# A change to a kernel

A Trainium2 kernel in raw Bass. Each change is traced through the code before it is run; then its result is given, and at the end why.

## The inputs

From the reference program:

~~~python
kernel_name = 'mk_gnn_preln_d2_gnn_r32_9eaa1b'
~~~

The reference program's inputs, by name, type and shape:

~~~text
x: float32 [50000, 128]
src: int32 [25000]
dst: int32 [25000]
edge_weight: float32 [25000]
L0_gnn_W1: float32 [257, 128]
L0_gnn_b1: float32 [128]
L0_gnn_W2: float32 [128, 128]
L0_gnn_b2: float32 [128]
L0_gnn_U1: float32 [256, 128]
L0_gnn_c1: float32 [128]
L0_gnn_U2: float32 [128, 128]
L0_gnn_c2: float32 [128]
L1_gnn_W: float32 [128, 128]
L1_gnn_bias: float32 [128]
L1_gnn_gamma: float32 [128]
L1_gnn_beta: float32 [128]
~~~

## The kernel

This version passes the check below. Parts that the changes do not touch are left out, as marked.

~~~python
from contextlib import ExitStack
import concourse.bass as bass
from concourse import mybir
F32 = mybir.dt.float32
BF16 = mybir.dt.bfloat16
I32 = mybir.dt.int32
ALU = mybir.AluOpType
ACT = mybir.ActivationFunctionType
AXIS_X, AXIS_C = mybir.AxisListType.X, mybir.AxisListType.C
P = 128
D = 128
J = 4
G = P * J
LN_EPS = 1e-5
BN_EPS = 1e-5
SLOPE = 0.01
XW = D + 3
MEAN, SCALE, DINV = D, D + 1, D + 2
RESTART = 1e30
def gnn_kernel(nc, x, src, dst, w, W1, b1, W2, b2, U1, c1, U2, c2, W, bias, gamma, beta, out):
    N = x.shape[0]
    E = src.shape[0]
    EG = -(-E // G)
    ET = EG * J
    NG = -(-N // G)
    LAST_BASE = N - G
    DOUBLE = ((NG - 1) * G - LAST_BASE) // J
    assert NG == 2 * EG and EG % 2 == 1 and ((NG - 1) * G - LAST_BASE) % J == 0
    EC = 2 * P
    EQ = EG * G // EC
    EFULL = E // EC
    EREST = E - EFULL * EC
    assert EQ == EFULL + 1 and EREST > 1
    KEPT = 9
    NOWHERE = 2 * N
    SORT_C = 28
    SORT_W = EG * G // SORT_C
    sorted_d = [nc.dram_tensor(n, (E, 1), dt, kind="Internal").ap()
                for n, dt in (("src_s", I32), ("dst_s", I32), ("w_s", F32))]
    key_d = nc.dram_tensor("key_d", (EG * G, 1), F32, kind="Internal").ap()
    rank_d = nc.dram_tensor("rank_d", (EG * G, 1), F32, kind="Internal").ap()
    x1_d = nc.dram_tensor("x1_d", (N, XW), F32, kind="Internal").ap()
    xe_d = nc.dram_tensor("xe_d", (EG * P, J * XW), F32, kind="Internal").ap()
    act_d = nc.dram_tensor("act_d", (NG * P, G), F32, kind="Internal").ap()
    acte_d = nc.dram_tensor("acte_d", (EG * P, G), F32, kind="Internal").ap()
    pen_d = nc.dram_tensor("pen_d", (EG, G), F32, kind="Internal").ap()
    keep_d = nc.dram_tensor("keep_d", (EG, G), F32, kind="Internal").ap()
    share_d = nc.dram_tensor("share_d", (EG, G), F32, kind="Internal").ap()
    w_d = nc.dram_tensor("w_d", (EQ, 9, EC), BF16, kind="Internal").ap()
    def rows(table, t, width):
        if isinstance(t, int):
            base = min(t * G, LAST_BASE)
            part = table[base:base + G, 0:width]
        else:
            part = table[bass.ds(t * G, G), 0:width]
        return part.rearrange("(p j) f -> p (j f)", j=J)
    def block_rows(table, t):
        return table[bass.ds(t * P, P), :] if not isinstance(t, int) else table[t * P:(t + 1) * P, :]
    def cols(t, n):
        return bass.ds(t * n, n) if not isinstance(t, int) else slice(t * n, (t + 1) * n)
    ctx = ExitStack()
    with ctx:
        def sb(name, shape, dt=F32):
            return ctx.enter_context(nc.sbuf_tensor(name, shape, dt))
        def sem(name):
            return ctx.enter_context(nc.semaphore(name))
        def sems(name, n=2):
            return [sem(f"{name}{k}") for k in range(n)]
        ident = sb("ident", [P, P])
        ones_row = sb("ones_row", [1, P])
        w1a, w1b, w2 = sb("w1a", [P, D]), sb("w1b", [P, D]), sb("w2", [P, D])
        u1a, u1b, u2, wg = sb("u1a", [P, D]), sb("u1b", [P, D]), sb("u2", [P, D]), sb("wg", [P, D])
        w1w = sb("w1w", [1, D])
        w1w_parts = [sb(f"w1w_part{n}", [1, D], BF16) for n in range(3)]
        w1w9 = sb("w1w9", [9, D], BF16)
        b1c, b2c, c1c, biasc = sb("b1c", [P, 1]), sb("b2c", [P, 1]), sb("c1c", [P, 1]), sb("biasc", [P, 1])
        gammac, betac = sb("gammac", [P, 1]), sb("betac", [P, 1])
        eps_col, one_col = sb("eps_col", [P, 1]), sb("one_col", [P, 1])
        c2_row = sb("c2_row", [1, G])
        c2_parts = [sb(f"c2_part{n}", [1, G], BF16) for n in range(3)]
        c2_three = sb("c2_three", [3, G], BF16)
        ones_bf = sb("ones_bf", [3, P], BF16)
        src_t, dst_t, put_t = sb("src_t", [P, ET], I32), sb("dst_t", [P, ET], I32), sb("put_t", [P, ET], I32)
        late_t = sb("late_t", [P, ET], I32)
        count_t, dinv_t = sb("count_t", [P, ET]), sb("dinv_t", [P, ET])
        stats = sb("stats", [P, NG + EG, 6])
        def ring(name, shape, n=2, dt=F32):
            return [sb(f"{name}{k}", shape, dt) for k in range(n)]
        xg = ring("xg", [P, 2 * J * XW], 4)
        hg = ring("hg", [P, G])
        hs, hd = ring("hs", [P, G]), ring("hd", [P, G], 4)
        ze, ms = ring("ze", [P, G]), ring("ms", [P, G])
        scan = ring("scan", [P, G])
        keepb = ring("keepb", [P, G], 4)
        wrow = ring("wrow", [9, G], 2, BF16)
        zr = ring("zr", [P, G])
        xe = ring("xe", [P, J * XW], 4)
        get_idx = ring("get_idx", [P, 2 * J], 4, I32)
        put_idx = ring("put_idx", [P, J], 4, I32)
        xn = ring("xn", [P, G], 8)
        hn = ring("hn", [P, G], 4)
        tn = ring("tn", [P, G])
        zn = ring("zn", [P, G], 4)
        x1n = ring("x1n", [P, J * XW], 4)
        st0, mv0, sd0, rs0 = (ring(n, [P, 16] + w_) for n, w_ in (("st0", [6]), ("mv0", [2]), ("sd0", []), ("rs0", [])))
        nb0 = ring("nb0", [P, 3 * J])
        st1, sd1, rs1 = (ring(n, [P, 12] + w_) for n, w_ in (("st1", [6]), ("sd1", []), ("rs1", [])))
        bank = [ctx.enter_context(nc.psum_tensor(f"bank{k}", [P, 512], F32)) for k in range(8)]
        any_late = sb("any_late", [1, 1], I32)
        setup_ctx = ExitStack()
        def tmp(name, shape, dt=F32):
            return setup_ctx.enter_context(nc.sbuf_tensor(name, shape, dt))
        def tmp_ring(name, shape, n=2, dt=F32):
            return [tmp(f"{name}{k}", shape, dt) for k in range(n)]
        dst_a, prev_a, next_a, src_a = (tmp(n, [P, EC], I32) for n in ("dst_a", "prev_a", "next_a", "src_a"))
        w_a = tmp("w_a", [P, EC])
        pen_a, keep_a, local_a, allkeep_a, count_a, put_a = (
            tmp(n, [P, EC]) for n in ("pen_a", "keep_a", "local_a", "allkeep_a", "count_a", "put_a"))
        srcf_a, dstf_a, same_a = tmp("srcf_a", [P, EC]), tmp("dstf_a", [P, EC]), tmp("same_a", [P, EC])
        ones_a, zeros_a = tmp("ones_a", [P, EC]), tmp("zeros_a", [P, EC])
        ends_r = tmp("ends_r", [1, 2 * EQ])
        carry_r = tmp("carry_r", [1, EQ + 1])
        carry_c = tmp("carry_c", [P, 1])
        share_a, deg_a = tmp("share_a", [P, EC]), tmp("deg_a", [P, EC])
        rest_row = tmp_ring("rest_row", [1, G])
        rest_a = tmp_ring("rest_a", [P, EC])
        w_parts = tmp_ring("w_part", [P, EC], 3, BF16)
        place_i = tmp("place_i", [P, SORT_W], I32)
        place_f, bkey, hit, hits = (tmp(n, [P, SORT_W]) for n in ("place_f", "bkey", "hit", "hits"))
        edge_i, edge_f, key_c, rank_c = (tmp("edge_i", [P, 1], I32), tmp("edge_f", [P, 1]),
                                          tmp("key_c", [P, 1]), tmp("rank_c", [P, 1]))
        key_t = tmp("key_t", [P, ET])
        rank_r, rank_i = tmp("rank_r", [1, SORT_W]), tmp("rank_i", [P, 1], I32)
        own = [tmp(f"own{n}", [P, 1], dt) for n, dt in enumerate((I32, I32, F32))]
        key_a, misorder_a = tmp("key_a", [P, EC]), tmp("misorder_a", [P, EC])
        misorders_f, misorders = tmp("misorders_f", [1, 1]), tmp("misorders", [1, 1], I32)
        s_order = sem("s_order")
        s_seen = sem("s_seen")
        s_sort = sem("s_sort")
        s_sorted = sem("s_sorted")
        s_blank = sem("s_blank")
        s_fill = sem("s_fill")
        s_weights = sem("s_weights")
        s_edges = sem("s_edges")
        bound_i, bound_f = tmp("bound_i", [P, 1], I32), tmp("bound_f", [P, 1])
        above_a, late_a, now_a = (tmp(n, [P, EC]) for n in ("above_a", "late_a", "now_a"))
        s_bound = sem("s_bound")
        s_late = sem("s_late")
        islate_a = tmp("islate_a", [P, EC])
        lates_r, upto_r = tmp("lates_r", [1, EC]), tmp("upto_r", [1, EC])
        s_flag = sem("s_flag")
        s_split = sem("s_split")
        s_deg = sem("s_deg")
        s_id = sem("s_id")
        s_arr = sem("s_arr")
        s_ends = sem("s_ends")
        s_carry = sem("s_carry")
        s_tr = sem("s_tr")
        s_tv = sem("s_tv")
        s_dv = sem("s_dv")
        s_masks = sem("s_masks")
        def col(v):
            return v.rearrange("(p o) -> p o", o=1)
        weight_loads = [
            (w1a[:, :], W1[0:D, :]), (w1b[:, :], W1[D:2 * D, :]), (w1w[:, :], W1[2 * D:2 * D + 1, :]),
            (w2[:, :], W2[:, :]), (u1a[:, :], U1[0:D, :]), (u1b[:, :], U1[D:2 * D, :]),
            (u2[:, :], U2[:, :]), (wg[:, :], W[:, :]),
            (b1c[:, :], col(b1)), (b2c[:, :], col(b2)), (c1c[:, :], col(c1)), (biasc[:, :], col(bias)),
            (gammac[:, :], col(gamma)), (betac[:, :], col(beta)),
        ] + [(c2_row[:, j * D:(j + 1) * D], c2.rearrange("(o f) -> o f", o=1)) for j in range(J)]
        N_WEIGHTS = len(weight_loads)
        s_held = sem("s_held")
        def wait(eng, signal, value):
            if not isinstance(value, int) or value > 0:
                eng.wait_ge(signal, value)
        def hold(eng, signal, value):
            if not isinstance(value, int) or value > 0:
                eng.wait_ge(signal, value)
                eng.sem_inc(s_held, 1)
        def steps(eng, n, step, first=8, last=1):
            assert first % 4 == 0 and (n - last) % 4 == 0
            for i in range(first):
                step(i, i % 4, i // 4)
            with eng.Fori(first // 4, (n - last) // 4) as h:
                for k in range(4):
                    step(4 * h + k, k, h)
            for i in range(n - last, n):
                step(i, i % 4, i // 4)
        def back(n, i, k, h):
            return i - n, (k - n) % 4, h + (k - n) // 4
        def there(i):
            return not isinstance(i, int) or 0 <= i < EG
        def fill2(k, h):
            return 2 * h + k // 2
        def by_tile(tile, width):
            return tile[:, :].rearrange("p (j a) -> p j a", a=width)
        a_get = sems("a_get", 4)
        a_gi = sem("a_gi")
        a_tr = sem("a_tr")
        a_ge = sem("a_ge")
        def gather(g, i, k, h):
            hold(g, a_tr, i - 3)
            hold(g, a_ge, i - 3)
            g.tensor_copy(get_idx[k][:, 0:J], src_t[:, cols(i, J)]).then_inc(a_gi, 1)
            g.tensor_copy(get_idx[k][:, J:2 * J], dst_t[:, cols(i, J)]).then_inc(a_gi, 1)
            hold(g, a_gi, 2 * i + 2)
            for j in range(2 * J):
                g.indirect_dma_start(
                    out=xg[k][:, j * D:(j + 1) * D], out_offset=None, in_=x[:, :],
                    in_offset=bass.IndirectOffsetOnAxis(ap=get_idx[k][:, j:j + 1], axis=0),
                    bounds_check=N - 1, oob_is_err=False).then_inc(a_get[k], 16)
        def flat(v, a, b):
            return v[a:b].rearrange("(q c) -> q c", c=EC)
        def line(v, a, b):
            return v[a:b].rearrange("(q c) -> q c", q=1)
        def load_edges(eng, tile, v, signal):
            eng.dma_start(tile[0:EFULL, :], flat(v, 0, EFULL * EC)).then_inc(signal, 16)
            eng.dma_start(tile[EFULL:EQ, 0:EREST], line(v, EFULL * EC, E)).then_inc(signal, 16)
        def load_before(eng, v, signal):
            full = EFULL * EC
            eng.dma_start(prev_a[0:1, 1:EC], line(v, 0, EC - 1)).then_inc(signal, 16)
            eng.dma_start(prev_a[1:EFULL, :], flat(v, EC - 1, full - 1)).then_inc(signal, 16)
            eng.dma_start(prev_a[EFULL:EQ, 0:EREST], line(v, full - 1, E - 1)).then_inc(signal, 16)
        def sort_edges(g):
            count = [0]
            def step(instruction):
                count[0] += 1
                instruction.then_inc(s_sort, 1)
                g.wait_ge(s_sort, count[0])
            step(g.iota(place_i[:, :], pattern=[[1, SORT_W]], base=0, channel_multiplier=0))
            step(g.tensor_copy(place_f[:, :], place_i[:, :]))
            step(g.iota(edge_i[:, :], pattern=[[0, 1]], base=0, channel_multiplier=1))
            step(g.tensor_scalar(key_a[0:EQ, :], dst_a[0:EQ, :], 2.0, None, ALU.mult))
            g.dma_start(key_d.rearrange("(q c) o -> q (c o)", c=EC), key_a[0:EQ, :]).then_inc(s_seen, 16)
            hold(g, s_seen, 16 * 6)
            with g.Fori(0, ET) as t:
                g.dma_start(key_t[:, bass.ds(t, 1)], key_d[bass.ds(t * P, P), :]).then_inc(s_seen, 16)
                hold(g, s_seen, 16 * t + 16 * 7)
            BEFORE = 16 * (6 + ET)
            STEPS, DMAS = 4 + 6 * ET, 16 * 2
            with g.Fori(0, SORT_C) as c:
                steps0, dmas0 = c * STEPS + count[0], c * DMAS + BEFORE
                chunk = key_d[bass.ds(c * SORT_W, SORT_W), :].rearrange("(q e) o -> q (e o)", q=1)
                g.dma_start(bkey[:, :], chunk.to_broadcast([P, SORT_W])).then_inc(s_seen, 16)
                g.memset(hits[:, :], 0.0).then_inc(s_sort, 1)
                g.tensor_copy(edge_f[:, :], edge_i[:, :]).then_inc(s_sort, 1)
                hold(g, s_sort, steps0 + 2)
                hold(g, s_seen, dmas0 + 16)
                with g.Fori(0, ET) as t:
                    first = steps0 + 6 * t + 3
                    g.tensor_copy(key_c[:, :], key_t[:, bass.ds(t, 1)]).then_inc(s_sort, 1)
                    hold(g, s_sort, first)
                    g.tensor_scalar(hit[:, :], place_f[:, :], edge_f[:, :], key_c[:, :],
                                    ALU.is_le, ALU.add).then_inc(s_sort, 1)
                    hold(g, s_sort, first + 1)
                    g.tensor_tensor(hit[:, :], hit[:, :], bkey[:, :], ALU.subtract).then_inc(s_sort, 1)
                    hold(g, s_sort, first + 2)
                    g.tensor_scalar(hit[:, :], hit[:, :], 0.0, None, ALU.is_le).then_inc(s_sort, 1)
                    hold(g, s_sort, first + 3)
                    g.tensor_tensor(hits[:, :], hits[:, :], hit[:, :], ALU.add).then_inc(s_sort, 1)
                    g.tensor_scalar(edge_f[:, :], edge_f[:, :], float(P), None, ALU.add).then_inc(s_sort, 1)
                    hold(g, s_sort, first + 5)
                g.tensor_reduce(rank_r[:, :], hits[:, :], AXIS_C, ALU.add).then_inc(s_sort, 1)
                g.tensor_scalar(place_f[:, :], place_f[:, :], float(SORT_W), None, ALU.add).then_inc(s_sort, 1)
                hold(g, s_sort, steps0 + STEPS)
                g.dma_start(rank_d[bass.ds(c * SORT_W, SORT_W), :].rearrange("(q e) o -> q (e o)", q=1),
                            rank_r[:, :]).then_inc(s_seen, 16)
                hold(g, s_seen, dmas0 + DMAS)
            steps1, dmas1 = count[0] + SORT_C * STEPS, BEFORE + SORT_C * DMAS
            def tile(t, n):
                at = bass.ds(t * P, n) if not isinstance(t, int) else slice(t * P, t * P + n)
                for to, of in zip(own, (src, dst, w)):
                    g.dma_start(to[0:n, :], of[at].rearrange("(p o) -> p o", o=1)).then_inc(s_seen, 16)
                g.dma_start(rank_c[0:n, :], rank_d[at, :]).then_inc(s_seen, 16)
                hold(g, s_seen, dmas1 + 16 * 7 * t + 16 * 4)
                g.tensor_copy(rank_i[0:n, :], rank_c[0:n, :]).then_inc(s_sort, 1)
                hold(g, s_sort, steps1 + t + 1)
                for to, of in zip(sorted_d, own):
                    g.indirect_dma_start(
                        out=to[:, :], in_=of[0:n, :],
                        out_offset=bass.IndirectOffsetOnAxis(ap=rank_i[0:n, 0:1], axis=0),
                        in_offset=None, bounds_check=E - 1, oob_is_err=False).then_inc(s_seen, 16)
                hold(g, s_seen, dmas1 + 16 * 7 * t + 16 * 7)
            with g.Fori(0, E // P) as t:
                tile(t, P)
            if E % P:
                tile(E // P, E % P)
        with nc.Block() as block:
            @block.gpsimd
            def _(g):
                g.memset(dst_a[:, :], N).then_inc(s_blank, 1)
                g.memset(prev_a[:, :], -1).then_inc(s_blank, 1)
                g.memset(next_a[:, :], N).then_inc(s_blank, 1)
                g.memset(src_a[:, :], 0).then_inc(s_blank, 1)
                g.memset(w_a[:, :], 0.0).then_inc(s_blank, 1)
                g.wait_ge(s_blank, 5)
                load_edges(g, dst_a, dst, s_seen)
                load_before(g, dst, s_seen)
                g.iota(bound_i[:, :], pattern=[[0, 1]], base=G, channel_multiplier=G).then_inc(s_bound, 1)
                g.memset(ident[:, :], 0.0).then_inc(s_id, 1)
                g.wait_ge(s_id, 1)
                g.affine_select(out=ident[:, :], in_=ident[:, :], compare_op=ALU.not_equal, fill=1.0,
                                base=0, pattern=[[-1, P]], channel_multiplier=1).then_inc(s_id, 1)
                g.wait_ge(s_order, 4)
                unsorted = g.value_load(misorders[0:1, 0:1])
                with g.If(unsorted > 0):
                    g.wait_ge(s_edges, 48)
                    sort_edges(g)
                g.sem_inc(s_sorted, 1)
                g.wait_ge(s_tv, 2)
                gather(g, 0, 0, 0)
            @block.sync
            def _(sp):
                by_dst = [v.rearrange("e o -> (e o)") for v in sorted_d]
                full = EFULL * EC
                for to, of in zip(by_dst, (src, dst, w)):
                    sp.dma_start(to, of[:]).then_inc(s_edges, 16)
                sp.wait_ge(s_edges, 48)
                sp.wait_ge(s_sorted, 1)
                for tile, v in zip((src_a, dst_a, w_a), by_dst):
                    load_edges(sp, tile, v, s_edges)
                load_before(sp, by_dst[1], s_edges)
                sp.dma_start(next_a[0:EFULL, :], flat(by_dst[1], 1, full + 1)).then_inc(s_edges, 16)
                sp.dma_start(next_a[EFULL:EQ, 0:EREST - 1], line(by_dst[1], full + 1, E)).then_inc(s_edges, 16)
                sp.wait_ge(s_edges, 16 * 14)
                sp.wait_ge(s_arr, 2)
                sp.dma_start(pen_d.rearrange("s (h c) -> (s h) c", c=EC), pen_a[0:EQ, :]).then_inc(s_masks, 16)
                sp.dma_start(keep_d.rearrange("s (h c) -> (s h) c", c=EC), keep_a[0:EQ, :]).then_inc(s_masks, 16)
                sp.wait_ge(s_dv, 6)
                sp.dma_start(share_d.rearrange("s (h c) -> (s h) c", c=EC), share_a[0:EQ, :]).then_inc(s_masks, 16)
                sp.wait_ge(s_weights, 16 * N_WEIGHTS)
            @block.scalar
            def _(act):
                for to, of in weight_loads:
                    act.dma_start(to, of).then_inc(s_weights, 16)
                act.wait_ge(s_arr, 12)
                nc.scalar.activation(deg_a[0:EQ, :], count_a[0:EQ, :], ACT.Sqrt, bias=one_col[0:EQ, :]).then_inc(s_deg, 1)
                act.wait_ge(s_tv, 5)
                nc.scalar.activation(dinv_t[:, :], count_t[:, :], ACT.Sqrt, bias=one_col[:, :]).then_inc(s_deg, 1)
            @block.vector
            def _(dve):
                v = nc.vector
                def indices(k, to):
                    dve.wait_ge(s_tr, k + 1)
                    v.tensor_copy(to[:, :].rearrange("p (q h) -> p h q", h=2),
                                  bank[2 + k][:, 0:2 * EQ].rearrange("p (h q) -> p h q", h=2)).then_inc(s_tv, 1)
                v.memset(ones_a[:, :], 1.0).then_inc(s_fill, 1)
                v.memset(zeros_a[:, :], 0.0).then_inc(s_fill, 1)
                v.memset(eps_col[:, :], LN_EPS).then_inc(s_fill, 1)
                v.memset(one_col[:, :], 1.0).then_inc(s_fill, 1)
                v.memset(ones_row[:, :], 1.0).then_inc(s_fill, 1)
                v.memset(carry_r[:, :], 0.0).then_inc(s_fill, 1)
                dve.wait_ge(s_seen, 16 * 5)
                v.tensor_tensor(misorder_a[0:EQ, :], prev_a[0:EQ, :], dst_a[0:EQ, :], ALU.is_gt).then_inc(s_order, 1)
                dve.wait_ge(s_order, 2)
                v.tensor_reduce(misorders_f[:, :], bank[7][0:1, 0:EC], AXIS_X, ALU.add).then_inc(s_order, 1)
                dve.wait_ge(s_order, 3)
                v.tensor_copy(misorders[:, :], misorders_f[:, :]).then_inc(s_order, 1)
                dve.wait_ge(s_edges, 16 * 14)
                dve.wait_ge(s_fill, 6)
                q = slice(0, EQ)
                v.tensor_tensor(same_a[q, :], prev_a[q, :], dst_a[q, :], ALU.subtract).then_inc(s_dv, 1)
                dve.wait_ge(s_dv, 1)
                v.tensor_scalar(pen_a[q, :], same_a[q, :], RESTART, None, ALU.mult).then_inc(s_arr, 1)
                v.tensor_scalar(keep_a[q, :], same_a[q, :], 0.0, None, ALU.is_equal).then_inc(s_arr, 1)
                dve.wait_ge(s_arr, 2)
                v.tensor_tensor_scan(local_a[q, :], keep_a[q, :], ones_a[q, :], 0.0, ALU.mult, ALU.add).then_inc(s_arr, 1)
                v.tensor_tensor_scan(allkeep_a[q, :], keep_a[q, :], zeros_a[q, :], 1.0, ALU.mult, ALU.add).then_inc(s_arr, 1)
                v.tensor_copy(srcf_a[q, :], src_a[q, :]).then_inc(s_arr, 1)
                v.tensor_copy(dstf_a[q, :], dst_a[q, :]).then_inc(s_arr, 1)
                v.tensor_copy(count_a[q, :], next_a[q, :]).then_inc(s_arr, 1)
                dve.wait_ge(s_arr, 7)
                v.tensor_tensor(same_a[q, :], count_a[q, :], dstf_a[q, :], ALU.is_equal).then_inc(s_arr, 1)
                dve.wait_ge(s_arr, 8)
                v.scalar_tensor_tensor(out=put_a[q, :], in0=same_a[q, :], scalar=float(NOWHERE), in1=dstf_a[q, :],
                                       op0=ALU.mult, op1=ALU.add).then_inc(s_arr, 1)
                indices(0, src_t)
                indices(1, dst_t)
                dve.wait_ge(s_bound, 1)
                v.tensor_copy(bound_f[:, :], bound_i[:, :]).then_inc(s_late, 1)
                dve.wait_ge(s_late, 1)
                v.tensor_scalar(above_a[q, :], dstf_a[q, :], bound_f[q, :], float(NOWHERE),
                                ALU.is_ge, ALU.mult).then_inc(s_late, 1)
                dve.wait_ge(s_late, 2)
                dve.wait_ge(s_arr, 9)
                v.scalar_tensor_tensor(out=late_a[q, :], in0=put_a[q, :], scalar=float(NOWHERE), in1=above_a[q, :],
                                       op0=ALU.add, op1=ALU.subtract).then_inc(s_late, 1)
                v.tensor_tensor(now_a[q, :], put_a[q, :], above_a[q, :], ALU.add).then_inc(s_late, 1)
                dve.wait_ge(s_late, 4)
                v.tensor_scalar(islate_a[q, :], late_a[q, :], float(N), None, ALU.is_lt).then_inc(s_late, 1)
                dve.wait_ge(s_ends, 1)
                v.tensor_copy(ends_r[:, :], bank[0][0:1, 0:2 * EQ]).then_inc(s_arr, 1)
                dve.wait_ge(s_arr, 10)
                v.tensor_tensor_scan(carry_r[:, 1:EQ + 1], ends_r[:, EQ:2 * EQ], ends_r[:, 0:EQ], 0.0,
                                     ALU.mult, ALU.add).then_inc(s_arr, 1)
                dve.wait_ge(s_carry, 1)
                v.tensor_copy(carry_c[q, :], bank[1][q, 0:1]).then_inc(s_dv, 1)
                dve.wait_ge(s_dv, 2)
                v.scalar_tensor_tensor(out=count_a[q, :], in0=allkeep_a[q, :], scalar=carry_c[q, :], in1=local_a[q, :],
                                       op0=ALU.mult, op1=ALU.add).then_inc(s_arr, 1)
                for k, to in ((2, put_t), (3, late_t), (4, count_t)):
                    indices(k, to)
                dve.wait_ge(s_flag, 1)
                v.tensor_copy(lates_r[:, :], bank[7][0:1, 0:EC]).then_inc(s_flag, 1)
                dve.wait_ge(s_flag, 2)
                v.tensor_tensor_scan(upto_r[:, :], ones_a[0:1, :], lates_r[:, :], 0.0, ALU.mult, ALU.add).then_inc(s_flag, 1)
                dve.wait_ge(s_flag, 3)
                v.tensor_copy(any_late[:, :], upto_r[:, EC - 1:EC]).then_inc(s_flag, 1)
                dve.wait_ge(s_deg, 2)
                v.reciprocal(dinv_t[:, :], dinv_t[:, :]).then_inc(s_dv, 1)
                v.reciprocal(share_a[q, :], deg_a[q, :]).then_inc(s_dv, 1)
                dve.wait_ge(s_dv, 4)
                v.tensor_tensor(deg_a[q, :], share_a[q, :], same_a[q, :], ALU.mult).then_inc(s_dv, 1)
                dve.wait_ge(s_dv, 5)
                v.tensor_tensor(share_a[q, :], share_a[q, :], deg_a[q, :], ALU.subtract).then_inc(s_dv, 1)
                for tile in x1n:
                    v.memset(tile[:, :].rearrange("p (j a) -> p j a", a=XW)[:, :, DINV], 1.0).then_inc(s_fill, 1)
            @block.tensor
            def _(pe):
                def transposed(k, of):
                    for h in range(2):
                        last = nc.tensor.transpose(bank[2 + k][:, h * EQ:(h + 1) * EQ],
                                                   of[0:EQ, h * P:(h + 1) * P], ident[0:EQ, 0:EQ])
                    last.then_inc(s_tr, 1)
                pe.wait_ge(s_fill, 6)
                pe.wait_ge(s_order, 1)
                nc.tensor.matmul(bank[7][0:1, 0:EC], one_col[0:EQ, :], misorder_a[0:EQ, :],
                                 start=True, stop=True).then_inc(s_order, 1)
                pe.wait_ge(s_id, 2)
                pe.wait_ge(s_arr, 4)
                for k, of in enumerate((local_a, allkeep_a)):
                    last = nc.tensor.matmul(bank[0][0:1, k * EQ:(k + 1) * EQ], of[0:EQ, EC - 1:EC],
                                            ident[0:EQ, 0:EQ], start=True, stop=True)
                last.then_inc(s_ends, 1)
                pe.wait_ge(s_arr, 6)
                transposed(0, srcf_a)
                transposed(1, dstf_a)
                pe.wait_ge(s_arr, 11)
                nc.tensor.matmul(bank[1][0:EQ, 0:1], carry_r[:, 0:EQ], ones_row[:, 0:1],
                                 start=True, stop=True).then_inc(s_carry, 1)
                pe.wait_ge(s_late, 4)
                transposed(2, now_a)
                transposed(3, late_a)
                pe.wait_ge(s_arr, 12)
                transposed(4, count_a)
                pe.wait_ge(s_late, 5)
                nc.tensor.matmul(bank[7][0:1, 0:EC], one_col[0:EQ, :], islate_a[0:EQ, :],
                                 start=True, stop=True).then_inc(s_flag, 1)
        def by_tile(tile, width):
            return tile[:, :].rearrange("p (j a) -> p j a", a=width)
        v, s, mm, tr = nc.vector, nc.scalar, nc.tensor.matmul, nc.tensor.transpose
        def late_rows(g, table, of, width, landing, signal, indexed):
            g.wait_ge(s_flag, 4)
            late = g.value_load(any_late[0:1, 0:1])
            with g.If(late > 0):
                with g.Fori(0, EG) as i:
                    g.dma_start(landing[:, :], block_rows(of, i)).then_inc(signal, 16)
                    g.tensor_copy(put_idx[0][:, :], late_t[:, cols(i, J)]).then_inc(indexed, 1)
                    hold(g, signal, 80 * i + 16)
                    hold(g, indexed, EG + i + 1)
                    for j in range(J):
                        g.indirect_dma_start(
                            out=table[:, :], in_=landing[:, j * width:(j + 1) * width],
                            out_offset=bass.IndirectOffsetOnAxis(ap=put_idx[0][:, j:j + 1], axis=0),
                            in_offset=None, bounds_check=N - 1, oob_is_err=False).then_inc(signal, 16)
                    hold(g, signal, 80 * i + 80)
        v, s, mm, tr = nc.vector, nc.scalar, nc.tensor.matmul, nc.tensor.transpose
        a_mask = sems("a_mask", 4)
        a_w = sems("a_w")
        a_put = sems("a_put", 4)
        a_lin = sems("a_lin", 4)
        a_x = sems("a_x", 8)
        a_x1 = sems("a_x1", 4)
        a_late = sem("a_late")
        a_pi = sem("a_pi")
        a_st, a_mv, a_sd, a_rs, a_nb = (sem("a_" + n) for n in ("st", "mv", "sd", "rs", "nb"))
        a_norm, a_dnorm = sem("a_norm"), sem("a_dnorm")
        a_relu = sem("a_relu")
        a_hid = sem("a_hid")
        a_ze = sem("a_ze")
        a_msg = sem("a_msg")
        a_ms = sem("a_ms")
        a_scan = sem("a_scan")
        a_pre = sem("a_pre")
        a_zr = sem("a_zr")
        a_nnorm, a_ntr, a_ntn, a_npre, a_nzn = (sem("a_" + n) for n in ("nnorm", "ntr", "ntn", "npre", "nzn"))
        a_ue, a_un = sem("a_ue"), sem("a_un")
        a_ne = sem("a_ne")
        a_st1, a_mv1, a_sd1, a_rs1 = (sem("a_" + n) for n in ("st1", "mv1", "sd1", "rs1"))
        a_fe, a_fn = sem("a_fe"), sem("a_fn")
        BT, BZ, BM, BN, BX = bank[0:2], bank[2], bank[3], bank[4], bank[5:8]
        with nc.Block() as block:
            @block.gpsimd
            def _(g):
                def scatter(i, k, h):
                    hold(g, a_put[k], 64 * h)
                    g.tensor_copy(put_idx[k][:, :], put_t[:, cols(i, J)]).then_inc(a_pi, 1)
                    hold(g, a_pi, i + 1)
                    hold(g, a_fe, i + 1)
                    for d in range(2):
                        hold(g, a_x1[2 * (k % 2) + d], 16 * fill2(k, h) + 16)
                    for j in range(J):
                        g.indirect_dma_start(
                            out=x1_d[:, :], in_=xe[k][:, j * XW:(j + 1) * XW],
                            out_offset=bass.IndirectOffsetOnAxis(ap=put_idx[k][:, j:j + 1], axis=0),
                            in_offset=None, bounds_check=N - 1, oob_is_err=False).then_inc(a_put[k], 16)
                def step(i, k, h):
                    if not isinstance(i, int) or i > 0:
                        gather(g, i, k, h)
                    if there(back(6, i, k, h)[0]):
                        scatter(*back(6, i, k, h))
                steps(g, EG, step)
                for i in range(EG - 6, EG):
                    scatter(i, i % 4, i // 4)
                for k in range(4):
                    g.wait_ge(a_put[k], 64 * ((EG + 3 - k) // 4))
                    g.wait_ge(a_lin[k], 16 * ((EG + 3 - k) // 4))
                    g.wait_ge(a_x1[k], 16 * ((EG + 1 - k // 2) // 2))
                late_rows(g, x1_d, xe_d, XW, xe[0], a_late, a_pi)
            @block.sync
            def _(sp):
                def nodes(i, k):
                    for d in range(2):
                        wait(sp, a_ne, 2 * (i - 4) + d + 1)
                        sp.dma_start(xn[2 * k + d][:, :], rows(x, 2 * i + d, D)).then_inc(a_x[2 * k + d], 16)
                def step(i, k, h):
                    if not isinstance(i, int) or i > 1:
                        nodes(i, k)
                    k2 = k % 2
                    wait(sp, a_scan, i - 3)
                    sp.dma_start(keepb[k][:, :], pen_d[cols(i, 1), :].to_broadcast([P, G])).then_inc(a_mask[k], 16)
                    wait(sp, a_hid, i - 1)
                    sp.dma_start(wrow[k2][:, :], w_d[cols(i, 2), :, :].rearrange("h r c -> r h c"))\
                      .then_inc(a_w[k2], 16)
                nodes(0, 0)
                nodes(1, 1)
                sp.wait_ge(s_split, 15)
                for n in range(3):
                    sp.dma_start(c2_three[n:n + 1, :], c2_parts[n][:, :]).then_inc(s_masks, 16)
                    for m in range(3):
                        sp.dma_start(w1w9[3 * m + n:3 * m + n + 1, :], w1w_parts[n][:, :]).then_inc(s_masks, 16)
                        sp.dma_start(w_d[:, 3 * n + m, :], w_parts[n][0:EQ, :]).then_inc(s_masks, 16)
                sp.wait_ge(s_masks, 16 * 24)
                steps(sp, EG, step)
            @block.vector
            def _(dve):
                q = slice(0, EQ)
                def finish(i, k, h):
                    k2 = k % 2
                    wait(dve, a_sd1, i + 1)
                    v.reciprocal(rs1[k2][:, :], sd1[k2][:, :]).then_inc(a_rs1, 1)
                    wait(dve, a_rs1, i + 1)
                    edge_rows = by_tile(xe[k], XW)
                    v.tensor_tensor(edge_rows[:, :, SCALE], rs1[k2][:, 0:J], dinv_t[:, cols(i, J)], ALU.mult)
                    v.tensor_copy(edge_rows[:, :, DINV], dinv_t[:, cols(i, J)]).then_inc(a_fe, 1)
                    for d in range(2):
                        v.tensor_copy(by_tile(x1n[2 * k2 + d], XW)[:, :, SCALE],
                                      rs1[k2][:, J + J * d:2 * J + J * d]).then_inc(a_fn, 1)
                def add_edges(i, k, h):
# ... lines 560 to 623 left out
                def step(i, k, h):
                    if there(i):
                        normalise(i, k, h)
                    if there(back(2, i, k, h)[0]):
                        add_edges(*back(2, i, k, h))
                        add_nodes(*back(2, i, k, h))
                    if there(back(1, i, k, h)[0]):
                        scan_step(*back(1, i, k, h))
                    if there(back(-1, i, k, h)[0]):
                        statistics(*back(-1, i, k, h))
                    if there(back(3, i, k, h)[0]):
                        finish(*back(3, i, k, h))
                    if there(back(-1, i, k, h)[0]):
                        moments(*back(-1, i, k, h))
                    if there(back(2, i, k, h)[0]):
                        statistics1(*back(2, i, k, h))
# ... lines 640 to 710 left out
                def step(i, k, h):
                    k2 = k % 2
                    if there(back(1, i, k, h)[0]):
                        message_bias(*back(1, i, k, h))
                    if there(back(3, i, k, h)[0]):
                        deviations1(*back(3, i, k, h))
                    if there(i):
                        wait(act, a_nb, i + 1)
                        wait(act, a_tr, i - 1)
                        normalise(hg[k2], xg[k][:, G:2 * G], k, 0).then_inc(a_dnorm, 1)
                        node_normalise(i, k, 0)
                        wait(act, a_tr, i + 1)
                        wait(act, a_hid, i - 1)
                        s.activation(hs[k2][:, :], BT[0][:, :], ACT.Relu)
                        wait(act, a_pre, i - 3)
                        s.activation(hd[k][:, :], BT[1][:, :], ACT.Relu).then_inc(a_relu, 1)
                        node_normalise(i, k, 1)
                    if there(back(1, i, k, h)[0]):
                        node_hidden(*back(1, i, k, h)[:2], 0)
                        node_hidden(*back(1, i, k, h)[:2], 1)
                    if there(i):
                        wait(act, a_hid, i + 1)
                        wait(act, a_msg, i - 1)
                        s.activation(ze[k2][:, :], BZ[:, :], ACT.Relu, bias=b1c[:, :]).then_inc(a_ze, 1)
                    if there(i):
                        node_relu(i, k, 0)
                        node_relu(i, k, 1)
                    if there(back(-1, i, k, h)[0]):
                        deviations(*back(-1, i, k, h))
                    if there(back(1, i, k, h)[0]):
                        update_relu(*back(1, i, k, h))
                    if there(back(3, i, k, h)[0]):
                        store(*back(3, i, k, h))
# ... lines 744 to 785 left out
                def step(i, k, h):
                    k2 = k % 2
                    if there(back(2, i, k, h)[0]):
                        update(*back(2, i, k, h))
                    if there(i):
                        wait(pe, a_norm, i + 1)
                        wait(pe, a_dnorm, i + 1)
                        wait(pe, a_ntn, 2 * i)
                        for n, tile in enumerate((xg[k], hg[k2])):
                            for j in range(J):
                                last = tr(BT[n][:, j * P:(j + 1) * P], tile[:, j * D:(j + 1) * D], ident[:, :])
                        last.then_inc(a_tr, 1)
                    if there(back(1, i, k, h)[0]):
                        for d in range(2):
                            node_pre(i - 1, d)
                    if there(i):
                        wait(pe, a_relu, i + 1)
                        wait(pe, a_w[k2], 16 * fill2(k, h) + 16)
                        wait(pe, a_zr, i - 1)
                        mm(BZ[:, :], w1w9[:, :], wrow[k2][:, :], start=True, stop=False)
                        mm(BZ[:, :], w1a[:, :], hs[k2][:, :], start=False, stop=False)
                        mm(BZ[:, :], w1b[:, :], hd[k][:, :], start=False, stop=True).then_inc(a_hid, 1)
                        node_transpose(i, k, 0)
                        node_transpose(i, k, 1)
                    if there(back(1, i, k, h)[0]):
                        pre(*back(1, i, k, h))
                    if there(i):
                        wait(pe, a_ze, i + 1)
                        wait(pe, a_nzn, 2 * i)
                        mm(BM[:, :], w2[:, :], ze[k2][:, :], start=True, stop=True).then_inc(a_msg, 1)
# ... lines 816 to 833 left out
        BW, BD, BN = bank[2], bank[3:5], bank[5:7]
        with nc.Block() as block:
            @block.gpsimd
            def _(g):
                def step(i, k, h):
                    hold(g, b_tr, i - 3)
                    g.tensor_copy(get_idx[k][:, 0:J], src_t[:, cols(i, J)]).then_inc(b_gi, 1)
                    hold(g, b_gi, i + 1)
                    for j in range(J):
                        g.indirect_dma_start(
                            out=xg[k][:, j * XW:(j + 1) * XW], out_offset=None, in_=x1_d[:, :],
                            in_offset=bass.IndirectOffsetOnAxis(ap=get_idx[k][:, j:j + 1], axis=0),
                            bounds_check=N - 1, oob_is_err=False).then_inc(b_get[k], 16)
                steps(g, EG, step, 4, KEPT)
            @block.sync
            def _(sp):
                def step(i, k, h):
                    wait(sp, b_tr, i - 3)
                    sp.dma_start(xe[k][:, :], block_rows(xe_d, i)).then_inc(b_xe[k], 16)
                    wait(sp, b_scan, i - 3)
                    sp.dma_start(keepb[k][:, :], keep_d[cols(i, 1), :].to_broadcast([P, G])).then_inc(b_mask[k], 16)
                    wait(sp, b_wd, i - 3)
                    sp.dma_start(hd[k][:, :], share_d[cols(i, 1), :].to_broadcast([P, G])).then_inc(b_mask[k], 16)
                    for d in range(2):
                        wait(sp, b_ntr, 2 * i + d - 3)
                        sp.dma_start(x1n[2 * (k % 2) + d][:, :], rows(x1_d, 2 * i + d, XW))\
                          .then_inc(b_x[2 * (k % 2) + d], 16)
                steps(sp, EG, step, 4, KEPT)
# ... lines 862 to 927 left out
                def step(i, k, h):
                    if there(back(1, i, k, h)[0]):
                        scan_step(*back(1, i, k, h))
                    if there(i):
                        node_scales(i, k, h)
                    if there(back(-1, i, k, h)[0]):
                        normalise(*back(-1, i, k, h))
                    if there(back(1, i, k, h)[0]):
                        degree_step(*back(1, i, k, h))
                    if there(back(2, i, k, h)[0]):
                        activation(*back(2, i, k, h))
# ... lines 939 to 956 left out
                def step(i, k, h):
                    k2 = k % 2
                    if there(back(2, i, k, h)[0]):
                        edge_bias(*back(2, i, k, h))
                    if there(i):
                        wait(act, b_tr, i + 1)
                        wait(act, b_scan, i - 1)
                        s.activation(hs[k2][:, :], bank[0][:, :], ACT.Relu)
                        wait(act, b_w, i - 1)
                        s.activation(hg[k2][:, :], bank[1][:, :], ACT.Relu).then_inc(b_relu, 1)
                        wait(act, b_sc, 4 * i + 4)
                        for d in range(2):
                            x1 = by_tile(x1n[2 * k2 + d], XW)
                            for j in range(J):
                                m = J * d + j
                                last = s.activation(x1[:, j, 0:D], x1[:, j, 0:D], ACT.Identity,
                                                    bias=nb0[k2][:, m:m + 1], scale=rs1[k2][:, m:m + 1])
                            last.then_inc(b_nnorm, 1)
                    if there(back(1, i, k, h)[0]):
                        for d in range(2):
                            b = back(1, i, k, h)
                            wait(act, b_nw, 2 * b[0] + d + 1)
                            wait(act, b_nact, 2 * b[0] + d - 3)
                            s.activation(hn[2 * (b[1] % 2) + d][:, :], BN[d][:, :], ACT.Identity,
                                         bias=biasc[:, :]).then_inc(b_nb, 1)
                    if there(i):
                        for d in range(2):
                            wait(act, b_ntr, 2 * i + d + 1)
                            wait(act, b_nw, 2 * i + d - 1)
                            s.activation(tn[d][:, :], BD[d][:, :], ACT.Relu).then_inc(b_nrelu, 1)
                    if there(back(2, i, k, h)[0]) and not kept_tile(back(2, i, k, h)[0], 0):
                        store_edges(*back(2, i, k, h))
                        store_nodes(*back(2, i, k, h))
# ... lines 990 to 997 left out
            def _(pe):
                def times_w(i, k, h):
                    wait(pe, b_scan, i + 1)
                    wait(pe, b_wd, i)
                    mm(BW[:, :], wg[:, :], hg[k % 2][:, :], start=True, stop=False)
                    mm(BW[:, :], wg[:, :], scan[k % 2][:, :], start=False, stop=True).then_inc(b_w, 1)
                def step(i, k, h):
                    if there(i):
                        wait(pe, b_norm, i + 1)
                        wait(pe, b_relu, i)
                        for n, tile in enumerate((xg[k], xe[k])):
                            for j in range(J):
                                last = tr(bank[n][:, j * P:(j + 1) * P], tile[:, j * XW:j * XW + D], ident[:, :])
                        last.then_inc(b_tr, 1)
                    if there(back(1, i, k, h)[0]):
                        times_w(*back(1, i, k, h))
                        for d in range(2):
                            wait(pe, b_nrelu, 2 * (i - 1) + d + 1)
                            wait(pe, b_nb, 2 * (i - 1) + d - 1)
                            mm(BN[d][:, :], wg[:, :], tn[d][:, :], start=True, stop=True).then_inc(b_nw, 1)
                    if there(i):
                        for d in range(2):
                            wait(pe, b_nnorm, 2 * i + d + 1)
                            wait(pe, b_nrelu, 2 * i + d - 1)
                            for j in range(J):
                                last = tr(BD[d][:, j * P:(j + 1) * P], x1n[2 * (k % 2) + d][:, j * XW:j * XW + D],
                                          ident[:, :])
                            last.then_inc(b_ntr, 1)
                steps(pe, EG, step, 4, KEPT)
                step(EG, EG % 4, EG // 4)
# ... lines 1028 to 1039 left out
        NE = EG * G
        NALL = N + NE
# ... lines 1042 to 1049 left out
            def _(g):
                def scatter(i, k, h):
                    hold(g, o_put[k], 64 * h)
                    g.tensor_copy(put_idx[k][:, :], put_t[:, cols(i, J)]).then_inc(o_pi, 1)
                    hold(g, o_pi, i + 1)
                    hold(g, o_sum, 3 * i + 3)
                    with g.If(late > 0):
                        g.dma_start(block_rows(acte_d, i), hn[k][:, :]).then_inc(o_keep, 16)
                        hold(g, o_keep, 16 * i + 16)
                    for d in range(2):
                        hold(g, o_st[2 * (k % 2) + d], 16 * fill2(k, h) + 16)
                    for j in range(J):
                        g.indirect_dma_start(
                            out=out[:, :], in_=hn[k][:, j * D:(j + 1) * D],
                            out_offset=bass.IndirectOffsetOnAxis(ap=put_idx[k][:, j:j + 1], axis=0),
                            in_offset=None, bounds_check=N - 1, oob_is_err=False).then_inc(o_put[k], 16)
                g.wait_ge(s_flag, 4)
                late = g.value_load(any_late[0:1, 0:1])
                steps(g, EG, scatter, 4, KEPT)
                for k in range(4):
                    g.wait_ge(o_put[k], 64 * ((EG + 3 - k) // 4))
                    g.wait_ge(o_st[k], 16 * ((EG + 1 - k // 2) // 2))
                late_rows(g, out, acte_d, D, hn[0], o_late, o_pi)
            @block.sync
            def _(sp):
                def step(i, k, h):
                    for n in range(3):
                        if not kept_tile(i, n):
                            wait(sp, o_y, 3 * (i - 4) + n + 1)
                            a = block_rows(act_d, 2 * i + n) if n < 2 else block_rows(acte_d, i)
                            sp.dma_start(oa[n][k][:, :], a).then_inc(o_ld[n][k], 16)
                        wait(sp, o_sum, 3 * (i - 4) + n + 1)
                        r = rows(x1_d, 2 * i + n, XW) if n < 2 else block_rows(xe_d, i)
                        sp.dma_start(ox[n][k][:, :], r).then_inc(o_ld[n][k], 16)
                steps(sp, EG, step, 4, KEPT)
# ... lines 1085 to 1111 left out
                def step(i, k, h):
                    for n in range(3):
                        wait(dve, o_tr, 3 * i + n + 1)
                        wait(dve, o_ld[n][k], loaded(i, h))
                        if n < 2:
                            k4 = 2 * (k % 2) + n
                            wait(dve, o_st[k4], 16 * fill2(k, h))
                            to = oo[k4]
                        else:
                            wait(dve, o_put[k], 64 * h)
                            to = hn[k]
                        last = v.tensor_tensor(by_tile(to, D), by_tile(bank[(3 * k + n) % 6], D),
                                               by_tile(ox[n][k], XW)[:, :, 0:D], ALU.add)
                        last.then_inc(o_sum, 1)
                steps(dve, EG, step, 4, KEPT)
            @block.scalar
            def _(act):
                act.wait_ge(o_chain, 12)
                s.activation(small["std"][:, :], small["var"][:, :], ACT.Sqrt, bias=eps_col[:, :]).then_inc(o_std, 1)
                act.wait_ge(o_coef, 1)
                def store(i, k, h):
                    for n in range(2):
                        k4 = 2 * (k % 2) + n
                        wait(act, o_sum, 3 * i + n + 1)
                        if isinstance(i, int) and 2 * i + n == NG - 1:
                            act.wait_ge(o_st[k4 - 1], 16 * (fill2(k, h) + 1))
                        act.dma_start(rows(out, 2 * i + n, D), oo[k4][:, :]).then_inc(o_st[k4], 16)
                def step(i, k, h):
                    for n in range(3):
                        y = oy[n][k % 2]
                        if not kept_tile(i, n):
                            wait(act, o_ld[n][k], loaded(i, h))
                        wait(act, o_tr, 3 * (i - 2) + n + 1)
                        s.activation(y[:, :], (kept_tile(i, n) or oa[n][k])[:, :], ACT.Identity, bias=small["shift"][:, :],
                                     scale=small["scale"][:, :]).then_inc(o_y, 1)
                    if there(back(1, i, k, h)[0]):
                        store(*back(1, i, k, h))
                steps(act, EG, step, 4, KEPT)
                store(EG - 1, (EG - 1) % 4, (EG - 1) // 4)
                for k in range(4):
                    act.wait_ge(o_st[k], 16 * ((EG + 1 - k // 2) // 2))
            @block.tensor
            def _(pe):
                def step(i, k, h):
                    for n in range(3):
                        wait(pe, o_y, 3 * i + n + 1)
                        wait(pe, o_sum, 3 * (i - 2) + n + 1)
                        for j in range(J):
                            last = tr(bank[(3 * k + n) % 6][:, j * D:(j + 1) * D],
                                      oy[n][k % 2][:, j * P:(j + 1) * P], ident[:, :])
                        last.then_inc(o_tr, 1)
                steps(pe, EG, step, 4, KEPT)
_INPUTS = ["x", "src", "dst", "edge_weight", "L0_gnn_W1", "L0_gnn_b1", "L0_gnn_W2", "L0_gnn_b2", "L0_gnn_U1",
           "L0_gnn_c1", "L0_gnn_U2", "L0_gnn_c2", "L1_gnn_W", "L1_gnn_bias", "L1_gnn_gamma", "L1_gnn_beta"]
def kernel(**inputs):
# ... lines 1167 to 1172 left out
    for name in _INPUTS:
        a = np.ascontiguousarray(inputs[name])
        arrays[f"in_{name}"] = a
        args.append(nc.dram_tensor(f"in_{name}", a.shape, mb.dt.from_np(a.dtype), kind="ExternalInput").ap())
    out = nc.dram_tensor("out_x", arrays["in_x"].shape, mb.dt.float32, kind="ExternalOutput").ap()
# ... lines 1178 to 1181 left out
~~~

## The check

Each version is built for the chip and then run in the instruction-level simulator with its race detector on. The run must end, and the outputs must be finite and agree with the reference within bounds. A version can fail by a data race, a semaphore race, a deadlock, NaN or inf, wrong values, a read of memory that it has not written, or a refusal by the build. The simulator fills memory that was never written with NaN and refuses most reads of bytes that still belong to an earlier tile.

## Change 1, to the kernel above

~~~diff
--- before.py
+++ after.py
@@ -232,11 +232,11 @@
             step(g.iota(edge_i[:, :], pattern=[[0, 1]], base=0, channel_multiplier=1))
             step(g.tensor_scalar(key_a[0:EQ, :], dst_a[0:EQ, :], 2.0, None, ALU.mult))
             g.dma_start(key_d.rearrange("(q c) o -> q (c o)", c=EC), key_a[0:EQ, :]).then_inc(s_seen, 16)
-            hold(g, s_seen, 16 * 6)
+            hold(g, s_seen, 16)
             with g.Fori(0, ET) as t:
                 g.dma_start(key_t[:, bass.ds(t, 1)], key_d[bass.ds(t * P, P), :]).then_inc(s_seen, 16)
-                hold(g, s_seen, 16 * t + 16 * 7)
-            BEFORE = 16 * (6 + ET)
+                hold(g, s_seen, 16 * t + 16 * 2)
+            BEFORE = 16 * (1 + ET)
             STEPS, DMAS = 4 + 6 * ET, 16 * 2
             with g.Fori(0, SORT_C) as c:
                 steps0, dmas0 = c * STEPS + count[0], c * DMAS + BEFORE
@@ -293,9 +293,6 @@
                 g.memset(next_a[:, :], N).then_inc(s_blank, 1)
                 g.memset(src_a[:, :], 0).then_inc(s_blank, 1)
                 g.memset(w_a[:, :], 0.0).then_inc(s_blank, 1)
-                g.wait_ge(s_blank, 5)
-                load_edges(g, dst_a, dst, s_seen)
-                load_before(g, dst, s_seen)
                 g.iota(bound_i[:, :], pattern=[[0, 1]], base=G, channel_multiplier=G).then_inc(s_bound, 1)
                 g.memset(ident[:, :], 0.0).then_inc(s_id, 1)
                 g.wait_ge(s_id, 1)
@@ -304,7 +301,7 @@
                 g.wait_ge(s_order, 4)
                 unsorted = g.value_load(misorders[0:1, 0:1])
                 with g.If(unsorted > 0):
-                    g.wait_ge(s_edges, 48)
+                    g.wait_ge(s_edges, 16 * 8)
                     sort_edges(g)
                 g.sem_inc(s_sorted, 1)
                 g.wait_ge(s_tv, 2)
@@ -313,16 +310,18 @@
             def _(sp):
                 by_dst = [v.rearrange("e o -> (e o)") for v in sorted_d]
                 full = EFULL * EC
+                load_edges(sp, dst_a, dst, s_edges)
+                load_before(sp, dst, s_edges)
                 for to, of in zip(by_dst, (src, dst, w)):
                     sp.dma_start(to, of[:]).then_inc(s_edges, 16)
-                sp.wait_ge(s_edges, 48)
+                sp.wait_ge(s_edges, 16 * 8)
                 sp.wait_ge(s_sorted, 1)
                 for tile, v in zip((src_a, dst_a, w_a), by_dst):
                     load_edges(sp, tile, v, s_edges)
                 load_before(sp, by_dst[1], s_edges)
                 sp.dma_start(next_a[0:EFULL, :], flat(by_dst[1], 1, full + 1)).then_inc(s_edges, 16)
                 sp.dma_start(next_a[EFULL:EQ, 0:EREST - 1], line(by_dst[1], full + 1, E)).then_inc(s_edges, 16)
-                sp.wait_ge(s_edges, 16 * 14)
+                sp.wait_ge(s_edges, 16 * 19)
                 sp.wait_ge(s_arr, 2)
                 sp.dma_start(pen_d.rearrange("s (h c) -> (s h) c", c=EC), pen_a[0:EQ, :]).then_inc(s_masks, 16)
                 sp.dma_start(keep_d.rearrange("s (h c) -> (s h) c", c=EC), keep_a[0:EQ, :]).then_inc(s_masks, 16)
@@ -350,13 +349,13 @@
                 v.memset(one_col[:, :], 1.0).then_inc(s_fill, 1)
                 v.memset(ones_row[:, :], 1.0).then_inc(s_fill, 1)
                 v.memset(carry_r[:, :], 0.0).then_inc(s_fill, 1)
-                dve.wait_ge(s_seen, 16 * 5)
+                dve.wait_ge(s_edges, 16 * 8)
                 v.tensor_tensor(misorder_a[0:EQ, :], prev_a[0:EQ, :], dst_a[0:EQ, :], ALU.is_gt).then_inc(s_order, 1)
                 dve.wait_ge(s_order, 2)
                 v.tensor_reduce(misorders_f[:, :], bank[7][0:1, 0:EC], AXIS_X, ALU.add).then_inc(s_order, 1)
                 dve.wait_ge(s_order, 3)
                 v.tensor_copy(misorders[:, :], misorders_f[:, :]).then_inc(s_order, 1)
-                dve.wait_ge(s_edges, 16 * 14)
+                dve.wait_ge(s_edges, 16 * 19)
                 dve.wait_ge(s_fill, 6)
                 q = slice(0, EQ)
                 v.tensor_tensor(same_a[q, :], prev_a[q, :], dst_a[q, :], ALU.subtract).then_inc(s_dv, 1)
~~~

### Trace

1. The diff, hunk by hunk.
 - `sort_edges`: the hold after the `key_d` store goes from `16 * 6` to `16`, the `key_t` loop hold from `16 * t + 16 * 7` to `16 * t + 16 * 2`, and `BEFORE` from `16 * (6 + ET)` to `16 * (1 + ET)`. All are on `s_seen`.
 - gpsimd set-up: `g.wait_ge(s_blank, 5)` and the two loads into `dst_a` and `prev_a` (5 DMAs on `s_seen`) are removed.
 - gpsimd If: the `s_edges` wait goes from 48 to `16 * 8`.
 - sync: the same two loads are added at the head of the queue, incrementing `s_edges`; the waits become `16 * 8` and `16 * 19`.
 - vector: the wait before `misorder_a` moves from `s_seen` 80 to `s_edges` `16 * 8`; the later wait goes from `16 * 14` to `16 * 19`.

2. Counts on `s_seen`. Its remaining producers are the DMAs inside `sort_edges`. The `key_d` store brings it to 16, matching `hold(g, s_seen, 16)`. In the `key_t` loop, t=0 brings 32 and the hold is 32; t=1 brings 48 and the hold is 48; the last trip, t=ET-1, brings 16*(ET+1), and the hold is 16*(ET-1)+32, the same number. `BEFORE` is 16*(1+ET), equal to that. In the chunk loop, c=0 loads `bkey` to `BEFORE`+16 and holds `dmas0 + 16`; the `rank_d` store brings `BEFORE`+32 and the hold is `dmas0 + DMAS`. The middle and last trips add 32 each. `dmas1` follows from `BEFORE`. In the printed text no other engine waits on `s_seen` now. The counts agree.

3. Counts on `s_edges`. `load_edges` issues 2 DMAs and `load_before` issues 3, so 5; the DRAM copies into `sorted_d` add 3. That is 8, or 128, matching `16 * 8` on three engines. After `s_sorted` come 3 × 2 loads, 3 from `load_before` and 2 for `next_a`, which is 11. The total is 19, or 304, matching `16 * 19` on sync and vector.

4. Can the wait at 128 be met by some of the later 11 DMAs? They follow `sp.wait_ge(s_edges, 16 * 8)` and `sp.wait_ge(s_sorted, 1)` in the sync program. So none is issued until all first 8 have completed. The full 128 therefore means all eight landed. This closes.

5. Deadlock? gpsimd waits for `s_order` 4. Vector reaches that through `misorder_a`, after `s_edges` 128; tensor does its matmul at `s_order` 1 and `s_fill` 6; vector then makes 3 and 4. The 8 sync DMAs wait for nothing. `g.sem_inc(s_sorted, 1)` then releases sync. There is no cycle.

6. Operands on the sync queue: `dst` to `dst_a` is int32 to int32, SBUF from DRAM, a plain copy with no cast. The Trainium skill's DMA page gives casts to the gpsimd queue alone; nothing here casts. Legal.

7. Who else writes `dst_a` and `prev_a`? gpsimd begins with `g.memset(dst_a[:, :], N).then_inc(s_blank, 1)` and `g.memset(prev_a[:, :], -1).then_inc(s_blank, 1)`. Each covers all 128 partitions and all 256 columns. The new sync loads write `tile[0:EFULL, :]` and `tile[EFULL:EQ, 0:EREST]` of `dst_a`, and `prev_a[0:1, 1:EC]`, `prev_a[1:EFULL, :]` and `prev_a[EFULL:EQ, 0:EREST]`. Those bytes lie inside the memset ranges. The question is what orders the memset before the load.

8. In the version before, `g.wait_ge(s_blank, 5)` stood between them. That line is removed, and in the printed code no other line waits on `s_blank`. On sync, the text before `load_edges(sp, dst_a, dst, s_edges)` is two Python assignments; there is no `wait_ge` there. This is the first block of the program, so no earlier block's end stands between the memsets and the loads either. The DMA queue of sync and the instruction stream of gpsimd are independent; the Trainium skill's architecture page says that engines run in parallel and synchronise only through semaphores, and that unsynchronised access to the same memory is a real hazard.

9. Does some indirect chain order them? The loads wait on nothing, so no chain can lead from the memset to the load. In the other direction, no wait precedes the memsets on gpsimd, so the load cannot be before the memset by any chain. The two write-write pairs, on `dst_a` and `prev_a`, are unordered on every schedule. Timing may happen to favour the memset, since a DMA's first byte takes about 0.6 µs on this path, but that is not an ordering.

10. Consequences for readers. Vector waits on `s_edges` 128 only, then reads `prev_a[0:EQ, :]` and `dst_a[0:EQ, :]`, including cells only the memset writes: `prev_a[0:1, 0:1]` and the tail of row `EFULL` from column `EREST`. In the version before, `s_seen` 80 implied the memsets, because the loads were issued after `s_blank` 5. Now nothing orders these reads after the memsets, which is a second unordered pair on the same tiles.

11. The other three tiles: `next_a`, `src_a` and `w_a` are loaded by sync after `s_sorted` 1. With the `s_blank` wait gone, that ordering rests on `g.wait_ge(s_id, 1)`, which waits for a later gpsimd memset. `g.sem_inc(s_sorted, 1)` itself is a sequencer instruction. The GPSIMD page of the Trainium skill says consecutive Pool instructions are no barrier between the cores, though each core takes its own share in order; completion of the later memset therefore likely implies the earlier ones. This place is weaker than step 9 and does not decide.

12. Effect on values if the race were to fall badly: a memset landing late would replace edge destinations by `N`, so the order test would be wrong, and the sort, when taken, would read wrong keys. The reload after `s_sorted` restores `dst_a` and `prev_a`, so an already ordered input could still give right numbers. The check has the race detector on, so the unordered writes count first.

13. Forecast. The semaphore totals are consistent, nothing hangs, and the operands are legal. The certain fault is the unordered pair of gpsimd memset and sync DMA writes to `dst_a` and `prev_a`, present on every schedule and at the very start of the program; the vector read of the memset cells follows it. The expected failure is a data race.

Verdict before the run: it fails with a data race (chance of passing: 4 in 100).

### Result

The version failed with a data race.

~~~text
RaceCondition: Single-core race (core 0)
WRITE(dst_a) without proper synchronization with prior op WRITE(dst_a) which is Pool instruction #5, but this WRITE is only synchronized with Pool instructions through #4. The current op is SDMA packets on HWDGE queue of SP (qSPDynamicHW) engines 0 (#0 on engine 0).
Prior Instruction I-52 :  PL Memset out=[dt.int32@dst_a_set:[[256, 128], [1, 256]]] mode=Const constant=50000  update:S[s_blank]++1
Current Instruction I-275 :  SP DMACopy out=[dt.int32@dst_a_set:[[256, 97], [1, 256]]] in=[dt.int32@in_dst_set:[[256, 97], [1, 256]]] queue=qSPDynamicHW mode=Copy oob_is_err=True cce_op=AluOpType.bypass single_packet=False ant_dge_precooked=True  update:S[s_edges]+=16
~~~

## Trying a fix

Steps 7 to 9 found this fault. Pool instruction #5 (I-52) is the `dst_a` memset that fills 50000 and raises `s_blank`; I-275 is sync's `load_edges` write of 97 rows. Sync needs the removed wait for `s_blank` 5, which covers `prev_a` too.

~~~diff
--- before.py
+++ after.py
@@ -311,4 +311,5 @@
                 by_dst = [v.rearrange("e o -> (e o)") for v in sorted_d]
                 full = EFULL * EC
+                sp.wait_ge(s_blank, 5)
                 load_edges(sp, dst_a, dst, s_edges)
                 load_before(sp, dst, s_edges)
~~~

All five blanking memsets now finish before any sync load. Vector and gpsimd inherit that order from `s_edges` 128, so the cells which only a memset fills are covered, and the reloads after `s_sorted` follow in sync's program. The totals of 128 and 304 stay. The memsets wait for nothing, so no cycle arises. The remaining risk is a second fault that this early race hid; it looks small. Chance of passing: 94 in 100.

The patched version passed the check.

The run passed, so the missing order was the fault and the patch cures it; the patched version was not run on a chip. The loads stay on the sync queue. Given up is an overlap: the three DRAM copies into `sorted_d` stand behind the new wait, although they touch no blanked tile. The one line guards `dst_a`, `prev_a` and the later loads together, and no run tested these separately. The printed code shows no other place to mend.

## Why change 1 failed

Writes to the same bytes from two independent streams need an order made by semaphores, directly or through a chain; step 8 gives the rule. Before the change `g.wait_ge(s_blank, 5)` stood in front of both loads in gpsimd's own program. A chip has the same missing order: a late memset could overwrite loaded destinations, and the order test and a sort taken from it would use them. Harm there is possible by timing; not run.

The trace in hindsight. The forecast was right, by the right cause: step 8 decided it, with the removed `s_blank` wait and the empty head of the sync program, and step 9 excluded an indirect chain. The recounts of steps 2 and 3 hold. Step 11 rested on a guess, "likely implies the earlier ones"; no run tested it alone, and the patched version no longer needs it, because sync waits for all five memsets before its first load. The unordered reads of step 10 are ordered there by the same wait. The message names the `dst_a` pair; the `prev_a` pair follows from the code alone.

To carry over. When a DMA moves to another engine's queue, check that each order it needs and had from a wait on the old queue, here the one after the memsets of its destination, still holds on the new one, by a wait there or by another chain of semaphores.
